# A change to a kernel

A Trainium2 kernel in raw Bass. Each change is traced through the code before it is run; then its result is given, and at the end why.

## The inputs

The reference program's inputs, by name, type and shape:

~~~text
x: float32 [32, 256, 256]
ctx_1024: float32 [32, 256, 256]
itok_BxS2_4_31999: int32 [32, 256]
ctxb_2048x64: float32 [32, 256, 64]
L0_xattn_A: float32 [64, 64]
L0_xattn_Bmat: float32 [256, 64]
L0_xattn_Cmat: float32 [64, 256]
L0_xattn_W_in: float32 [256, 256]
L0_xattn_b_in: float32 [256]
L0_xattn_W_qkv: float32 [768, 256]
L0_xattn_b_qkv: float32 [768]
L0_xattn_W_o: float32 [256, 256]
L0_xattn_b_o: float32 [256]
L0_xattn_W_prog: float32 [256, 64]
L0_xattn_b_prog: float32 [256]
L0_xattn_g1: float32 [256]
L0_xattn_beta1: float32 [256]
L0_xattn_g2: float32 [256]
L0_xattn_beta2: float32 [256]
~~~

## The kernel

This version passes the check below. Parts that the changes do not touch are left out, as marked.

~~~python
from contextlib import ExitStack
import concourse.bass as bass
from concourse import mybir
F32 = mybir.dt.float32
F32R = mybir.dt.float32r
ALU = mybir.AluOpType
ACT = mybir.ActivationFunctionType
AX = mybir.AxisListType
P = 128
EPS = 1e-5
def xattn_seq_kernel(nc, x, ctx_in, itok, probs, A, Bmat, Cmat, W_in, b_in, W_qkv, b_qkv, W_o, b_o,
                     W_prog, b_prog, g1, beta1, g2, beta2, out):
    B, T, H = x.shape
    S = A.shape[0]
    PR = probs.shape[2]
    HD = 32
    NH = H // HD
    NG = H // P
    NJ = P // HD
    NC = T // P
    STACK = 7 * 16
    MR = 3 * HD
    SCALE = float(HD) ** -0.5
    TQ = P // B
    BS = 16
    TO = T // 4
    GB = 4
    NK = TO // BS
    assert 2 * S == P and NK * 2 * GB == B and NK % 2 == 0
    stack = ExitStack()
    with stack:
        def sb(name, shape, dt=F32):
            return stack.enter_context(nc.sbuf_tensor(name, shape, dt))
        def sem(name):
            return stack.enter_context(nc.semaphore(name))
        def sem2(name):
            return [sem(f"{name}{i}") for i in range(2)]
        ident = sb("ident", [P, P])
# ... lines 39 to 42 left out
        wT_hi = sb("wT_hi", [P, NG, 3 * H], F32R)
        wT_lo = sb("wT_lo", [P, NG, 3 * H], F32R)
        woT = sb("woT", [P, NG, H])
# ... lines 46 to 48 left out
        vecs = sb("vecs", [P, 5, NG])
        bqk_perm = sb("bqk_perm", [P, 4])
        bv_nat = sb("bv_nat", [P, NG])
        bqk = sb("bqk", [P, 4])
        bv = sb("bv", [P, NG])
        bu = sb("bu", [P, 1])
        bo = sb("bo", [P, H])
        sel_batch = sb("sel_batch", [P, B])
        prob_part = sb("prob_part", [P, PR])
        prob_meanT = sb("prob_meanT", [PR, B])
        mod_rows = sb("mod_rows", [B, H])
        x_in = sb("x_in", [P, 2, NC, H])
# ... lines 61 to 89 left out
        resid = sb("resid", [P, B, NC, H])
        spare = iter(range(3, B))
        def in_resid(rows, a, width):
            return resid[0:rows, next(spare)].rearrange("p c h -> p (c h)")[:, 0:a * width]\
                .rearrange("p (a w) -> p a w", a=a)
        wqkv_nat = resid[:, 0:3].rearrange("p b c h -> p (b c) h")
        wo_nat = in_resid(P, NG, H)
        win_nat = in_resid(P, NG, H)
        bmat = in_resid(P, NG, S)
        a_twice = in_resid(S, 1, P)
        wprog_nat = in_resid(P, NG, PR)
        bo_row = in_resid(P, 1, H)
        bprog_row = in_resid(B, 1, H)
        yu = sb("yu", [P, T, B])
        yu_free = yu[:].rearrange("p t b -> p (t b)")
        prob_in = yu_free[:, 0:T // TQ * PR]
        wT = yu_free[:, 4096:4096 + NG * 3 * H].rearrange("p (k c) -> p k c", k=NG)
        wu_raw = yu_free[:, 6144:6144 + NG * S].rearrange("p (k s) -> p k s", k=NG)
        wprogT = yu_free[0:PR, 7168:7168 + H]
        ring = cn[:].rearrange("p a c h -> p (a c h)").rearrange("p (t b) -> p t b", b=B)
        yu_stage = xn[:, 0].rearrange("p c h -> p (c h)").rearrange("p (b t) -> p b t", t=TO)
        out_tile = [x_in[:].rearrange("p a c h -> p (a c) h"), c_in[:].rearrange("p a c h -> p (a c) h")]
        unit = [stack.enter_context(nc.psum_tensor(f"unit{i}", [P, NJ, T], F32)) for i in range(2)]
        bank = [stack.enter_context(nc.psum_tensor(f"bank{i}", [P, 2, T], F32)) for i in range(4)]
        bank_x, bank_c = bank[0:2]
        bank_o = bank[2:4]
        mod_dram = nc.dram_tensor("mod_scratch", [B, H], F32).ap()
        weights_in = sem("weights_in")
        wqkv_in = sem("wqkv_in")
        probs_in = sem("probs_in")
        mod_out = sem("mod_out")
        consts_pool = sem("consts_pool")
        consts_dve = sem("consts_dve")
        set_t = sem("set_t")
        set_e = sem("set_e")
        xc_in = sem2("xc_in")
        mod_in = sem2("mod_in")
        stats1_done = sem("stats1_done")
        norm1_done = sem("norm1_done")
        resid_pre = sem("resid_pre")
# ... lines 130 to 178 left out
        def wait(eng, s, value):
            if isinstance(value, int) and value <= 0:
                return
            eng.wait_ge(s, value)
        def wait_apart(eng, s, value):
            if isinstance(value, int) and value <= 0:
                return
            eng.wait_ge(s, value)
            if not isinstance(value, int):
                eng.nop(nofuse=True)
        def slots(eng, one_slot, first=-4):
            for s in range(first, 3):
                one_slot(s, s // 2, s % 2)
            with eng.Fori(1, B // 2 - 3) as i:
                one_slot(2 * i + 1, i, 1)
                one_slot(2 * i + 2, i + 1, 0)
            for s in range(B - 5, B + 2):
                one_slot(s, s // 2, s % 2)
        def has(s, lead):
            return not isinstance(s, int) or 0 <= s + lead < B
        block = stack.enter_context(nc.Block())
        @block.sync
        def _(sp):
            loads = [
                (wo_nat, W_o.rearrange("(r p) h -> p r h", p=P)),
                (win_nat, W_in.rearrange("(r p) h -> p r h", p=P)),
                (bmat, Bmat.rearrange("(r p) s -> p r s", p=P)),
                (a_twice[:, 0, 0:S], A), (a_twice[:, 0, S:P], A),
                (wprog_nat, W_prog.rearrange("(r p) s -> p r s", p=P)),
                (c2[0:S, :], Cmat), (c2[S:P, :], Cmat),
                (bo_row[:, 0], b_o.rearrange("(a h) -> a h", a=1).broadcast_to([P, H])),
                (bprog_row[:, 0], b_prog.rearrange("(a h) -> a h", a=1).broadcast_to([B, H])),
                (bv_nat[:], b_qkv[2 * H:3 * H].rearrange("(g p) -> p g", p=P)),
            ]
            for n, v in enumerate((g1, beta1, g2, beta2, b_in)):
                loads.append((vecs[:, n, :], v.rearrange("(g p) -> p g", p=P)))
            perm = b_qkv[0:2 * H].rearrange("(g j d) -> j d g", j=NJ, d=HD)
            for j in range(NJ):
                loads.append((bqk_perm[j:P:NJ, :], perm[j]))
            assert len(loads) == 20
            def load_xc(b, parity):
                wait_apart(sp, norm1_done, b - 1)
                wait_apart(sp, resid_pre, b - 1)
                sp.dma_start(x_in[:, parity], x[b].rearrange("(c p) h -> p c h", p=P)
                             if isinstance(b, int) else
                             x[bass.ds(b, 1)].rearrange("a (c p) h -> p (a c) h", p=P)).then_inc(xc_in[parity], 16)
                sp.dma_start(c_in[:, parity], ctx_in[b].rearrange("(c p) h -> p c h", p=P)
                             if isinstance(b, int) else
                             ctx_in[bass.ds(b, 1)].rearrange("a (c p) h -> p (a c) h", p=P)).then_inc(xc_in[parity], 16)
            sp.dma_start(wqkv_nat, W_qkv.rearrange("(r p) h -> p r h", p=P)).then_inc(wqkv_in, 16)
            load_xc(0, 0)
            load_xc(1, 1)
            sp.dma_start(prob_in, probs.rearrange("b (k t) s -> (b k) (t s)", k=TQ)).then_inc(probs_in, 16)
            for dst, src in loads:
                sp.dma_start(dst, src, allow_slow_non_contiguous=True).then_inc(weights_in, 16)
            def one_slot(s, pair, parity):
                other = 1 - parity
                if has(s, 4):
                    load_xc(s + 4, parity)
                if isinstance(s, int) and s == 0:
                    sp.wait_ge(set_e, 12)
                    sp.dma_start(mod_dram, mod_rows[:]).then_inc(mod_out, 16)
                    sp.wait_ge(mod_out, 16)
                if has(s, -1):
                    wait_apart(sp, resid_done, s - 2)
                    sp.dma_start(mod_b[:, other, :],
                                 (mod_dram[s - 1:s] if isinstance(s, int) else mod_dram[bass.ds(s - 1, 1)])
                                 .broadcast_to([P, H])).then_inc(mod_in[other], 16)
                if has(s, 1):
                    wait_apart(sp, logit_psum, 4 * s)
                    sp.dma_start(q_stack[other][MR:MR + NH].bitcast(F32).rearrange("p j g (n w) -> p (j g n) w", w=P),
                                 zeros[:].unsqueeze(1).broadcast_to([NH, NJ * NG * T // P, P]))\
                        .then_inc(stack_in[other], 16)
                    for n, (ready, dst) in enumerate(((q_split, q_stack), (k_split, k_stack))):
                        wait_apart(sp, ready, s + 2)
                        for r in range(3):
                            lo = r == (1 if n == 0 else 2)
                            src = (qk_lo if lo else qk_hi)[:, n].bitcast(F32).rearrange("p g t -> p (g t)")
                            sp.dma_start(dst[other][HD * r:HD * r + HD].bitcast(F32)
                                         .rearrange("p j g t -> p j (g t)"), src).then_inc(stack_in[other], 16)
            slots(sp, one_slot, first=-2)
            for c in range(T // TO):
                with sp.Fori(0, NK) as k:
                    for g in range(2):
                        wait_apart(sp, out_done[g], NK * c + k + 2)
                        sp.dma_start(out[bass.ds(2 * GB * k + GB * g, GB), TO * c:TO * c + TO].rearrange("b t h -> t b h"),
                                     out_tile[g][TO * (c % 2):TO * (c % 2) + TO]).then_inc(stored[g], 16)
            for g in range(2):
                sp.wait_ge(stored[g], 16 * (B // (2 * GB) * (T // TO) + 1))
        @block.gpsimd
        def _(pool):
            pool.memset(ident[:], 0.0).then_inc(consts_pool, 1)
            pool.memset(sel_batch[:], 1.0 / T).then_inc(consts_pool, 1)
            pool.wait_ge(consts_pool, 2)
            pool.affine_select(out=ident[:], in_=ident[:], compare_op=ALU.not_equal, fill=1.0, base=0,
                               pattern=[[-1, P]], channel_multiplier=1).then_inc(consts_pool, 1)
            pool.affine_select(out=sel_batch[:], in_=sel_batch[:], compare_op=ALU.is_ge, fill=0.0, base=0,
                               pattern=[[-TQ, B]], channel_multiplier=1).then_inc(consts_pool, 1)
            pool.wait_ge(consts_pool, 4)
            pool.affine_select(out=sel_batch[:], in_=sel_batch[:], compare_op=ALU.is_ge, fill=0.0, base=TQ - 1,
                               pattern=[[TQ, B]], channel_multiplier=-1).then_inc(consts_pool, 1)
            pool.wait_ge(consts_pool, 5)
            pool.memset(neg_max[:], 0.0).then_inc(consts_pool, 1)
            pool.memset(zeros[:], 0.0).then_inc(consts_pool, 1)
            pool.wait_ge(consts_pool, 7)
            for n in range(2):
                pool.tensor_copy(k_stack[n][MR:P], ident[MR:P, MR:MR + NH].rearrange("p (g j) -> p j g", j=NJ)
                                 .unsqueeze(3).broadcast_to([P - MR, NJ, NG, T])).then_inc(consts_pool, 1)
            pool.wait_ge(consts_pool, 9)
            pool.wait_ge(consts_dve, 2)
            def one_slot(s, pair, parity):
                other = 1 - parity
                def take_residual():
                    wait(pool, stats1_done, s + 4)
                    for c in range(NC):
                        dst = resid[:, s + 3, c] if isinstance(s, int) else resid[:, bass.ds(s + 3, 1), c]
                        a = x_in[:, other, c]
                        bb = bo[:]
                        if not isinstance(s, int):
                            a = a.unsqueeze(1)
                            bb = bb.unsqueeze(1)
                        last = pool.tensor_tensor(dst, a, bb, ALU.add)
                    last.then_inc(resid_pre, 1)
                if has(s, 1):
                    for n, (ready, split, hi, lo) in enumerate(((xT_done, x_split, xnT_hi, xnT_lo),
                                                                (cT_done, c_split, cnT_hi, cnT_lo))):
                        wait(pool, ready, s + 2)
                        pool.tensor_tensor(lo[:], qk32[:, n], hi[:].bitcast(F32), ALU.subtract)\
                            .then_inc(split, 1)
                    if has(s, 0):
                        wait(pool, stack_in[parity], STACK * (pair + 1))
                    for n, (ready, split) in enumerate(((q_done, q_split), (k_done, k_split))):
                        wait(pool, ready, s + 2)
                        pool.tensor_tensor(qk_lo[:, n], qk32[:, n], qk_hi[:, n].bitcast(F32), ALU.subtract)\
                            .then_inc(split, 1)
                if has(s, 3) and has(s, -1):
                    take_residual()
                if has(s, -1):
                    wait(pool, x1_done, s)
                    wait(pool, mod_in[other], 16 * (pair + parity))
                    for c in range(NC):
                        dst = resid[:, s - 1, c] if isinstance(s, int) else resid[:, bass.ds(s - 1, 1), c]
                        a, bb = x1[:, c], mod_b[:, other]
                        if not isinstance(s, int):
                            a, bb = a.unsqueeze(1), bb.unsqueeze(1)
                        last = pool.tensor_tensor(dst, a, bb, ALU.add)
                    last.then_inc(resid_done, 1)
                if has(s, -1):
# ... lines 327 to 330 left out
                    for c in range(NC):
                        last = pool.tensor_scalar(xn2[:, c], x1[:, c], nmean2[:, c:c + 1], rstd2[:, c:c + 1],
                                                  ALU.add, ALU.mult)
                    last.then_inc(norm2_done, 1)
                if has(s, 3):
                    wait(pool, stats1_done, s + 4)
                    pool.tensor_tensor(rstd1[:, other], rstd1[:, other], minus_half[:], ALU.pow)\
                        .then_inc(pool_pow1, 1)
                    wait(pool, pool_pow1, s + 4)
                    wait(pool, xT_psum, s + 2)
                    wait_apart(pool, cT_psum, s + 2)
                    for n, (src, dst) in enumerate(((x_in, xn), (c_in, cn))):
                        for c in range(NC):
                            m = 2 * n + c
                            last = pool.tensor_scalar(dst[:, other, c], src[:, other, c],
                                                      nmean1[:, other, m:m + 1], rstd1[:, other, m:m + 1],
                                                      ALU.add, ALU.mult)
                    last.then_inc(norm1_done, 1)
                if has(s, 3) and not has(s, -1):
                    wait(pool, set_e, 13)
                    take_residual()
            slots(pool, one_slot)
            def load_u(k, h):
                wait_apart(pool, z_ready, BS * (k - 1) + 1)
                pool.tensor_copy(ring[S:P, BS * h:BS * h + BS, :], yu[S:P, bass.ds(BS * k, BS), :]).then_inc(u_loaded, 1)
            pool.wait_ge(resid_done, B)
            pool.wait_ge(cT_psum, B)
            pool.wait_ge(u_done, B)
            load_u(0, 0)
            load_u(1, 1)
            with pool.Fori(1, T // (2 * BS)) as i:
                for h in range(2):
                    load_u(2 * i + h, h)
        @block.scalar
        def _(act):
            act.wait_ge(set_e, 13)
            def split_in(s, pair, parity, n, ready, used, done):
                wait(act, ready, s + 2)
                wait(act, used, s + 2)
                if has(s, 0):
                    wait(act, stack_in[parity], STACK * (pair + 1))
                for dst in (qk32, qk_hi):
                    for g in range(NG):
                        last = act.activation(dst[:, n, g], bank_x[:, g], ACT.Identity,
                                              bias=bqk[:, 2 * n + g:2 * n + g + 1])
                last.then_inc(done, 1)
            def one_slot(s, pair, parity):
                other = 1 - parity
                if has(s, 1):
                    wait(act, xT_psum, s + 2)
                    wait(act, q_psum, s + 1)
                    wait(act, q_split, s + 1)
                    act.activation(qk32[:, 0], bank_x[:], ACT.Identity)
                    act.activation(xnT_hi[:], bank_x[:], ACT.Identity).then_inc(xT_done, 1)
                if has(s, -2):
                    wait(act, u_psum, s - 1)
                    dst = yu[S:P, :, s - 2:s - 1] if isinstance(s, int) else yu[S:P, :, bass.ds(s - 2, 1)]
                    act.activation(dst, bank_o[0][S:P, 0, :].unsqueeze(2), ACT.Identity,
                                   bias=bu[S:P, :]).then_inc(u_done, 1)
                if has(s, 1):
                    wait(act, cT_psum, s + 2)
                    wait(act, k_psum, s + 1)
                    wait(act, v_psum, s + 1)
                    wait(act, k_split, s + 1)
                    act.activation(qk32[:, 1], bank_c[:], ACT.Identity)
                    act.activation(cnT_hi[:], bank_c[:], ACT.Identity).then_inc(cT_done, 1)
                    split_in(s, pair, parity, 0, q_psum, x_split, q_done)
                if has(s, 0):
                    wait(act, maxT0_psum, s + 1)
                    act.activation(q_stack[parity][MR:MR + NH, :, :, 0:P].rearrange("p j g t -> p (j g) t"),
                                   unit[0][MR:MR + NH, 0:1, 0:P].broadcast_to([NH, NH, P]), ACT.Identity)\
                        .then_inc(maxT0_done, 1)
                if has(s, 1):
                    wait(act, v_psum, s + 2)
                    wait(act, pv_psum, 4 * s)
                    act.activation(v_sb[:, 1 - parity], bank_c[:], ACT.Identity).then_inc(v_done, 1)
                if has(s, 1):
                    split_in(s, pair, parity, 1, k_psum, c_split, k_done)
                if has(s, 0):
                    for n in range(4):
                        g, c = divmod(n, 2)
                        wait(act, logit_psum, 4 * s + n + 1)
                        wait(act, pv_psum, 4 * s + n - 1)
                        act.activation(probs_exp[n % 2][:], unit[n % 2][:], ACT.Exp,
                                       scale=SCALE).then_inc(exp_done, 1)
                if has(s, -1):
                    wait(act, x2T_psum, s)
                    wait(act, u_psum, s - 1)
                    act.activation(xn2T[:], bank_x[:], ACT.Identity).then_inc(x2T_done, 1)
            slots(act, one_slot)
            act.wait_ge(x2T_done, B)
# ... lines 422 to 431 left out
        def _(dve):
            dve.memset(ones_hd[:], 1.0).then_inc(consts_dve, 1)
            dve.memset(minus_half[:], -0.5)
            dve.memset(rsum[:], 0.0).then_inc(consts_dve, 1)
            for g in range(2):
                dve.memset(count_start[:, 2 * g:2 * g + 1], 0.0).then_inc(out_done[g], 1)
                dve.memset(count_start[:, 2 * g + 1:2 * g + 2], 0.0).then_inc(stored[g], 16)
            dve.memset(count_start[:, 4:5], 0.0).then_inc(ring_free, 2)
            dve.wait_ge(consts_dve, 2)
            for n in range(2):
                dve.tensor_copy(q_stack[n][MR:P].rearrange("p j g t -> p j (g t)"),
                                rsum[MR:P].rearrange("p g t -> p (g t)").unsqueeze(1)
                                .broadcast_to([P - MR, NJ, NG * T])).then_inc(consts_dve, 1)
            def statistics(b, pair, parity):
                wait(dve, xc_in[parity], 32 * (pair + 1))
                wait(dve, stats1_done, b)
                wait(dve, norm1_done, b - 1)
                for n, src in enumerate((x_in, c_in)):
                    for c in range(NC):
                        last = dve.bn_stats(stat1[:, 2 * n + c], src[:, parity, c])
                last.then_inc(dve_stat1, 1)
                wait_apart(dve, dve_stat1, b + 1)
                for m in range(4):
                    last = dve.bn_aggr(mv1[:, parity, m], stat1[:, m])
                last.then_inc(dve_mv1, 1)
                wait(dve, dve_mv1, b + 1)
                dve.tensor_scalar(nmean1[:, parity], mv1[:, parity, :, 0], -1.0, None, ALU.mult)
                dve.tensor_scalar(rstd1[:, parity], mv1[:, parity, :, 1], EPS, None, ALU.add)\
                    .then_inc(stats1_done, 1)
            statistics(0, 0, 0)
            for r in range(6):
                dve.wait_ge(set_t, r // 2 + 1)
                src = (unit[0], unit[1], bank_x)[r // 2]
                flat = (src[:].rearrange("p a b -> p (a b)"))[:, 256 * (r % 2):256 * (r % 2) + 256]
                flat = flat.rearrange("p (k c) -> p k c", k=NG)
                dst = wT[:, :, P * r:P * r + P]
                if r < 4:
                    for k in range(NG):
                        ins = dve.tensor_copy(dst[:, k].rearrange("p (d j) -> p d j", j=NJ),
                                              flat[:, k].rearrange("p (j d) -> p d j", j=NJ))
                else:
                    ins = dve.tensor_copy(dst, flat)
                ins.then_inc(set_e, 1)
            dve.wait_ge(probs_in, 16)
            dve.tensor_reduce(prob_part[:], prob_in.rearrange("p (t s) -> p s t", s=PR), AX.X, ALU.add)\
                .then_inc(consts_dve, 1)
            dve.wait_ge(weights_in, 16 * 20)
            statistics(1, 0, 1)
            dve.wait_ge(set_t, 4)
            for r in range(NG):
                ins = dve.tensor_copy(woT[:, :, P * r:P * r + P],
                                      bank_c[:, r].rearrange("p (k c) -> p k c", k=NG))
            ins.then_inc(set_e, 1)
            dve.wait_ge(set_t, 5)
            dve.tensor_copy(wprogT, bank[2][0:PR, 0, :])
            dve.tensor_copy(aT2[:], bank[2][:, 1, 0:S])
            dve.tensor_copy(wu_raw, bank[3][:, 0, 0:NG * S].rearrange("p (k s) -> p k s", k=NG))
            dve.tensor_copy(prob_meanT[:], bank[3][0:PR, 1, 0:B]).then_inc(set_e, 1)
            dve.wait_ge(set_t, 6)
            dve.tensor_tensor(bqk[:], bank_x[:, 0, 0:4], bqk_perm[:], ALU.add).then_inc(set_e, 1)
            dve.tensor_tensor(bv[:], bank_x[:, 0, 4:6], bv_nat[:], ALU.add).then_inc(set_e, 1)
            dve.tensor_copy(bu[S:P, :], bank_x[S:P, 0, 8:9]).then_inc(set_e, 1)
            dve.wait_ge(set_t, 7)
            dve.tensor_tensor(mod_rows[:], bank[2][0:B, 0, :], bprog_row[:, 0], ALU.add).then_inc(set_e, 1)
            dve.wait_ge(set_t, 8)
            dve.tensor_tensor(bo[:], bank_c[:, 0], bo_row[:, 0], ALU.add).then_inc(set_e, 1)
            for k in range(NG):
                dve.tensor_scalar(wT[:, k], wT[:, k], vecs[:, 0, k:k + 1], None, ALU.mult)
                ins = dve.tensor_scalar(wu[:, k], wu_raw[:, k], vecs[:, 2, k:k + 1], None, ALU.mult)
            ins.then_inc(set_e, 1)
            dve.wait_ge(set_e, 14)
            dve.tensor_copy(wT_hi[:], wT).then_inc(set_e, 1)
            dve.wait_ge(set_e, 15)
            dve.tensor_tensor(wT_lo[:], wT, wT_hi[:].bitcast(F32), ALU.subtract).then_inc(set_e, 1)
            def one_slot(s, pair, parity):
                other = 1 - parity
                def normalise(b, g):
                    wait(dve, pv_psum, 4 * b + 2 * g + 2)
                    if g == 0:
                        wait(dve, y_psum, b)
                    dve.reciprocal(rsum[:, g], bank_o[g][:, 1]).then_inc(rsum_done, 1)
                    wait(dve, rsum_done, 2 * b + g + 1)
                    dve.tensor_tensor(oT[:, g], bank_o[g][:, 0], rsum[:, g], ALU.mult).then_inc(oT_done, 1)
                if has(s, 0):
                    for n in range(4):
                        g, c = divmod(n, 2)
                        wait(dve, score_psum, 4 * s + n + 1)
                        if n == 0:
                            wait(dve, maxT1_psum, s)
                        dve.tensor_reduce(neg_max[:, c, MR + NJ * g:MR + NJ * g + NJ], unit[n % 2][:], AX.X, ALU.max,
                                          negate=True).then_inc(max_done, 1)
                    wait(dve, maxT1_psum, s + 1)
                    dve.tensor_copy(q_stack[parity][MR:MR + NH, :, :, P:T].rearrange("p j g t -> p (j g) t"),
                                    unit[1][MR:MR + NH, 0:1, P:T].broadcast_to([NH, NH, P])).then_inc(maxT1_done, 1)
                if has(s, 4):
                    statistics(s + 4, pair + 2, parity)
                if has(s, -1):
                    wait(dve, y_psum, s)
                    wait(dve, resid_done, s - 1)
                    wait(dve, norm2_done, s - 1)
                    wait(dve, resid_pre, s)
                    if isinstance(s, int):
                        dve.tensor_tensor(x1[:], bank_c[:], resid[:, s - 1], ALU.add).then_inc(x1_done, 1)
                    else:
                        dve.tensor_tensor(x1[:].unsqueeze(1), bank_c[:].unsqueeze(1), resid[:, bass.ds(s - 1, 1)], ALU.add)\
                            .then_inc(x1_done, 1)
                    wait(dve, x1_done, s)
                    for c in range(NC):
                        last = dve.bn_stats(stat2[:, c], x1[:, c])
                    last.then_inc(dve_stat2, 1)
                    wait_apart(dve, dve_stat2, s)
                    for c in range(NC):
                        last = dve.bn_aggr(mv2[:, c], stat2[:, c])
                    last.then_inc(dve_mv2, 1)
                    wait(dve, norm2_done, s - 1)
                    wait_apart(dve, dve_mv2, s)
                    dve.tensor_scalar(nmean2[:], mv2[:, :, 0], -1.0, None, ALU.mult)
                    dve.tensor_scalar(rstd2[:], mv2[:, :, 1], EPS, None, ALU.add).then_inc(stats2_done, 1)
                if has(s, 0):
                    normalise(s, 0)
                    normalise(s, 1)
            slots(dve, one_slot, first=-2)
            def write_back(k, h):
                wait(dve, y_ready, BS * k + BS + 1)
                dve.tensor_copy(yu[0:S, bass.ds(BS * k, BS), :], ring[0:S, BS * h:BS * h + BS, :]).then_inc(ring_free, 1)
            def outputs(c, k):
                q = NK * c + k
                dve.wait_ge(ring_free, NK * (c + 1) + 2)
                dve.tensor_copy(yu_stage, yu[:, TO * c:TO * c + TO, bass.ds(2 * GB * k, 2 * GB)]
                                .rearrange("p t b -> p b t")).then_inc(stage_done, 1)
                rows = slice(TO * (c % 2), TO * (c % 2) + TO)
                for g in range(2):
                    wait_apart(dve, stored[g], 16 * q + 16)
                    wait_apart(dve, out_psum, 2 * q + g + 1)
                    dve.tensor_tensor(out_tile[g][rows], unit[g][rows],
                                      resid[rows, bass.ds(2 * GB * k + GB * g, GB), c // 2], ALU.add)\
                        .then_inc(out_done[g], 1)
# ... lines 569 to 584 left out
        def _(pe):
            pe.wait_ge(consts_pool, 3)
            pe.wait_ge(wqkv_in, 16)
            for r in range(6):
                dst = (unit[0], unit[1], bank_x)[r // 2][:].rearrange("p a b -> p (a b)")
                for k in range(NG):
                    c = 256 * (r % 2) + P * k
                    last = pe.transpose(dst[:, c:c + P], wqkv_nat[:, r, P * k:P * k + P], ident[:])
                if r % 2:
                    last.then_inc(set_t, 1)
            pe.wait_ge(weights_in, 16 * 20)
            for r in range(NG):
                for k in range(NG):
                    last = pe.transpose(bank_c[:, r, P * k:P * k + P], wo_nat[:, r, P * k:P * k + P], ident[:])
            last.then_inc(set_t, 1)
            for r in range(NG):
                pe.transpose(bank[2][0:PR, 0, P * r:P * r + P], wprog_nat[:, r], ident[:])
            pe.transpose(bank[2][:, 1, 0:S], a_twice[:, 0], ident[0:S, 0:S])
            for k in range(NG):
                for m in range(NG):
                    pe.matmul(bank[3][:, 0, S * k:S * k + S], win_nat[:, m, P * k:P * k + P], bmat[:, m],
                              start=(m == 0), stop=(m == NG - 1))
            pe.wait_ge(consts_dve, 5)
            pe.wait_ge(consts_pool, 5)
            pe.matmul(bank[3][0:PR, 1, 0:B], prob_part[:], sel_batch[:], start=True, stop=True).then_inc(set_t, 1)
            pe.wait_ge(set_e, 8)
            for r in range(6):
                for k in range(NG):
                    pe.matmul(bank_x[:, 0, r:r + 1], wT[:, k, P * r:P * r + P], vecs[:, 1, k:k + 1],
                              start=(k == 0), stop=(k == NG - 1))
            for k in range(NG):
                pe.matmul(bank_x[S:P, 0, 8:9], wu_raw[:, k], vecs[:, 3, k:k + 1], start=(k == 0), stop=False)
            for m in range(NG):
                last = pe.matmul(bank_x[S:P, 0, 8:9], bmat[:, m], vecs[:, 4, m:m + 1], start=False, stop=(m == NG - 1))
            last.then_inc(set_t, 1)
            pe.matmul(bank[2][0:B, 0, :], prob_meanT[:], wprogT, start=True, stop=True).then_inc(set_t, 1)
            pe.wait_ge(set_e, 10)
            for k in range(NG):
                last = pe.matmul(bank_c[:, 0], bv[:, k:k + 1].broadcast_to([P, P]), woT[:, k],
                                 start=(k == 0), stop=(k == NG - 1))
            last.then_inc(set_t, 1)
            pe.wait_ge(set_e, 16)
            pe.wait_ge(consts_dve, 4)
            def transposes(src, other, dst):
                for c in range(NC):
                    for k in range(NG):
                        last = pe.transpose(dst[:, k, P * c:P * c + P], src[:, other, c, P * k:P * k + P], ident[:])
                return last
            def product3(bnk, left, right, low_ready, value):
                for n, (a, w) in enumerate(((0, 0), (0, 1), (1, 0))):
                    if a:
                        wait(pe, low_ready, value)
                    for m in range(2):
                        for k in range(NG):
                            last = pe.matmul(bnk[:, m], left(a, w, k, m), right(a, w, k),
                                             start=(n == 0 and m == 0 and k == 0),
                                             stop=(n == 2 and m == 1 and k == NG - 1))
                return last
            def project(n, bnk, src, low_ready, value):
                return product3(bnk, lambda a, w, k, g: (wT_lo if w else wT_hi)[:, k, H * n + P * g:H * n + P * g + P],
                                lambda a, w, k: src[a][:, k], low_ready, value)
            def project_v(low_ready, value):
                return product3(bank_c, lambda a, w, k, c: (cnT_lo if a else cnT_hi)[:, k, P * c:P * c + P],
                                lambda a, w, k: (wT_lo if w else wT_hi)[:, k, 2 * H:3 * H], low_ready, value)
            def one_slot(s, pair, parity):
                other = 1 - parity
                def scores(b, parity, n):
                    g, c = divmod(n, 2)
                    if n < 2:
                        wait(pe, exp_done, 4 * b - 1 + n)
                    else:
                        wait(pe, max_done, 4 * b + n - 1)
                    for j in range(NJ):
                        last = pe.matmul(unit[n % 2][:, j], q_stack[parity][:, j, g, P * c:P * c + P],
                                         k_stack[parity][:, j, g], start=True, stop=True)
                    last.then_inc(score_psum, 1)
                def maxima(c, done):
                    wait(pe, max_done, 4 * s + 3 + c)
                    pe.transpose(unit[c][0:MR + NH, 0, P * c:P * c + P], neg_max[:, c], ident[:]).then_inc(done, 1)
                def logits(n):
                    g, c = divmod(n, 2)
                    if n == 0:
                        wait(pe, maxT0_done, s + 1)
                        wait(pe, maxT1_done, s + 1)
                    elif n > 1:
                        wait(pe, exp_done, 4 * s + n - 1)
                    for j in range(NJ):
                        last = pe.matmul(unit[n % 2][:, j], k_stack[parity][:, j, g, P * c:P * c + P],
                                         q_stack[parity][:, j, g], start=True, stop=True)
                    last.then_inc(logit_psum, 1)
# ... lines 675 to 689 left out
                if has(s, 1):
                    wait(pe, norm1_done, s + 2)
                    wait(pe, k_done, s + 1)
                    wait(pe, x2T_done, s - 1)
                    transposes(xn, other, bank_x).then_inc(xT_psum, 1)
                if has(s, -2):
                    wait(pe, x2T_done, s - 1)
                    wait(pe, oT_done, 2 * s - 1 if has(s, -1) else 2 * B)
                    for k in range(NG):
                        last = pe.matmul(bank_o[0][S:P, 0, :], wu[:, k], xn2T[:, k], start=(k == 0), stop=(k == NG - 1))
                    last.then_inc(u_psum, 1)
                if has(s, 1):
                    wait(pe, v_done, s + 1)
                    wait(pe, x1_done, s - 1)
                    transposes(cn, other, bank_c).then_inc(cT_psum, 1)
                if has(s, 0):
                    scores(s, parity, 2)
                if has(s, 1):
                    wait(pe, xT_done, s + 2)
                    project(0, bank_x, (xnT_hi, xnT_lo), x_split, s + 2).then_inc(q_psum, 1)
                if has(s, 0):
                    scores(s, parity, 3)
# ... lines 712 to 717 left out
                if has(s, 1):
                    wait(pe, q_done, s + 2)
                    project(1, bank_x, (cnT_hi, cnT_lo), c_split, s + 2).then_inc(k_psum, 1)
                if has(s, 0):
                    logits(0)
# ... lines 723 to 741 left out
                if has(s, -1):
                    wait(pe, norm2_done, s)
                    if has(s, 1):
                        wait(pe, k_done, s + 2)
                    else:
                        wait(pe, x2T_done, s - 1)
                    for c in range(NC):
                        for k in range(NG):
                            last = pe.transpose(bank_x[:, k, P * c:P * c + P], xn2[:, c, P * k:P * k + P], ident[:])
                    last.then_inc(x2T_psum, 1)
                if has(s, 1):
                    wait(pe, stack_in[other], STACK * (pair + parity + 1))
                    scores(s + 1, other, 0)
                    scores(s + 1, other, 1)
            slots(pe, one_slot)
            def output(c, k, n):
                q, g = NK * c + k, n // GB
                if n == 0:
                    pe.wait_ge(stage_done, q + 1)
                if n % GB == 0:
                    pe.wait_ge(out_done[g], q + 1)
                prod = pe.matmul(unit[g][TO * (c % 2):TO * (c % 2) + TO, n % GB], yu_stage[:, n], c2[:],
                                 start=True, stop=True)
                if n % GB == GB - 1:
                    prod.then_inc(out_psum, 1)
            for c in range(T // TO):
                with pe.Fori(0, NK // 2) as i:
                    for h in range(2):
                        k = 2 * i + h
                        pe.wait_ge(u_loaded, NK * c + k + 1)
                        for j in range(BS):
                            pe.wait_ge(y_ready, TO * c + BS * k + j + 1)
                            pe.matmul(bank[j % 2][0:S, 0, 0:B], aT2[:], ring[:, (BS * h + j - 1) % (2 * BS), :],
                                      start=True, stop=True).then_inc(z_ready, 1)
                            if c > 0 and j >= BS - 2 * GB:
                                output(c - 1, k, j - (BS - 2 * GB))
# ... lines 778 to 780 left out
_INS = ["x", "ctx_1024", "itok_BxS2_4_31999", "ctxb_2048x64", "L0_xattn_A", "L0_xattn_Bmat", "L0_xattn_Cmat",
        "L0_xattn_W_in", "L0_xattn_b_in", "L0_xattn_W_qkv", "L0_xattn_b_qkv", "L0_xattn_W_o", "L0_xattn_b_o",
        "L0_xattn_W_prog", "L0_xattn_b_prog", "L0_xattn_g1", "L0_xattn_beta1", "L0_xattn_g2", "L0_xattn_beta2"]
def kernel(**inputs):
# ... lines 785 to 790 left out
    for name in _INS:
        a = np.ascontiguousarray(inputs[name])
        arrays[f"in_{name}"] = a
        args.append(nc.dram_tensor(f"in_{name}", a.shape, mb.dt.from_np(a.dtype), kind="ExternalInput").ap())
    out = nc.dram_tensor("out_0", inputs["x"].shape, mb.dt.float32, kind="ExternalOutput").ap()
# ... lines 796 to 799 left out
~~~

## The check

Each version is built for the chip and then run in the instruction-level simulator with its race detector on. The run must end, and the outputs must be finite and agree with the reference within bounds. A version can fail by a data race, a semaphore race, a deadlock, NaN or inf, wrong values, a read of memory that it has not written, or a refusal by the build. The simulator fills memory that was never written with NaN and refuses most reads of bytes that still belong to an earlier tile.

## Change 1, to the kernel above

~~~diff
--- before.py
+++ after.py
@@ -116,7 +116,11 @@
         mod_dram = nc.dram_tensor("mod_scratch", [B, H], F32).ap()
         weights_in = sem("weights_in")
         wqkv_in = sem("wqkv_in")
+        vecs_in = sem("vecs_in")
         probs_in = sem("probs_in")
+        w_ready = sem("w_ready")
+        bias_psum = sem("bias_psum")
+        bias_ready = sem("bias_ready")
         mod_out = sem("mod_out")
         consts_pool = sem("consts_pool")
         consts_dve = sem("consts_dve")
@@ -208,14 +212,14 @@
                 (c2[0:S, :], Cmat), (c2[S:P, :], Cmat),
                 (bo_row[:, 0], b_o.rearrange("(a h) -> a h", a=1).broadcast_to([P, H])),
                 (bprog_row[:, 0], b_prog.rearrange("(a h) -> a h", a=1).broadcast_to([B, H])),
-                (bv_nat[:], b_qkv[2 * H:3 * H].rearrange("(g p) -> p g", p=P)),
             ]
+            early = [(bv_nat[:], b_qkv[2 * H:3 * H].rearrange("(g p) -> p g", p=P))]
             for n, v in enumerate((g1, beta1, g2, beta2, b_in)):
-                loads.append((vecs[:, n, :], v.rearrange("(g p) -> p g", p=P)))
+                early.append((vecs[:, n, :], v.rearrange("(g p) -> p g", p=P)))
             perm = b_qkv[0:2 * H].rearrange("(g j d) -> j d g", j=NJ, d=HD)
             for j in range(NJ):
-                loads.append((bqk_perm[j:P:NJ, :], perm[j]))
-            assert len(loads) == 20
+                early.append((bqk_perm[j:P:NJ, :], perm[j]))
+            assert len(early) == 10 and len(loads) == 10
             def load_xc(b, parity):
                 wait_apart(sp, norm1_done, b - 1)
                 wait_apart(sp, resid_pre, b - 1)
@@ -227,16 +231,18 @@
                              ctx_in[bass.ds(b, 1)].rearrange("a (c p) h -> p (a c) h", p=P)).then_inc(xc_in[parity], 16)
             sp.dma_start(wqkv_nat, W_qkv.rearrange("(r p) h -> p r h", p=P)).then_inc(wqkv_in, 16)
             load_xc(0, 0)
+            for dst, src in early:
+                sp.dma_start(dst, src, allow_slow_non_contiguous=True).then_inc(vecs_in, 16)
             load_xc(1, 1)
             sp.dma_start(prob_in, probs.rearrange("b (k t) s -> (b k) (t s)", k=TQ)).then_inc(probs_in, 16)
             for dst, src in loads:
                 sp.dma_start(dst, src, allow_slow_non_contiguous=True).then_inc(weights_in, 16)
             def one_slot(s, pair, parity):
                 other = 1 - parity
-                if has(s, 4):
+                if has(s, 4) and not (isinstance(s, int) and s < 0):
                     load_xc(s + 4, parity)
                 if isinstance(s, int) and s == 0:
-                    sp.wait_ge(set_e, 12)
+                    sp.wait_ge(set_e, 10)
                     sp.dma_start(mod_dram, mod_rows[:]).then_inc(mod_out, 16)
                     sp.wait_ge(mod_out, 16)
                 if has(s, -1):
@@ -256,7 +262,10 @@
                             src = (qk_lo if lo else qk_hi)[:, n].bitcast(F32).rearrange("p g t -> p (g t)")
                             sp.dma_start(dst[other][HD * r:HD * r + HD].bitcast(F32)
                                          .rearrange("p j g t -> p j (g t)"), src).then_inc(stack_in[other], 16)
-            slots(sp, one_slot, first=-2)
+                if isinstance(s, int) and s == -1:
+                    load_xc(2, 0)
+                    load_xc(3, 1)
+            slots(sp, one_slot, first=-1)
             for c in range(T // TO):
                 with sp.Fori(0, NK) as k:
                     for g in range(2):
@@ -288,13 +297,13 @@
             pool.wait_ge(consts_dve, 2)
             def one_slot(s, pair, parity):
                 other = 1 - parity
-                def take_residual():
-                    wait(pool, stats1_done, s + 4)
+                def take_residual(b, buf):
+                    wait(pool, stats1_done, b + 1)
                     for c in range(NC):
-                        dst = resid[:, s + 3, c] if isinstance(s, int) else resid[:, bass.ds(s + 3, 1), c]
-                        a = x_in[:, other, c]
+                        dst = resid[:, b, c] if isinstance(b, int) else resid[:, bass.ds(b, 1), c]
+                        a = x_in[:, buf, c]
                         bb = bo[:]
-                        if not isinstance(s, int):
+                        if not isinstance(b, int):
                             a = a.unsqueeze(1)
                             bb = bb.unsqueeze(1)
                         last = pool.tensor_tensor(dst, a, bb, ALU.add)
@@ -311,8 +320,15 @@
                         wait(pool, ready, s + 2)
                         pool.tensor_tensor(qk_lo[:, n], qk32[:, n], qk_hi[:, n].bitcast(F32), ALU.subtract)\
                             .then_inc(split, 1)
-                if has(s, 3) and has(s, -1):
-                    take_residual()
+                if isinstance(s, int) and s == -1:
+                    pool.wait_ge(set_e, 11)
+                    take_residual(0, 0)
+                    take_residual(1, 1)
+                elif isinstance(s, int) and s == 0:
+                    take_residual(2, 0)
+                    take_residual(3, 1)
+                elif has(s, 3) and has(s, 0):
+                    take_residual(s + 3, other)
                 if has(s, -1):
                     wait(pool, x1_done, s)
                     wait(pool, mod_in[other], 16 * (pair + parity))
@@ -346,9 +362,6 @@
                                                       nmean1[:, other, m:m + 1], rstd1[:, other, m:m + 1],
                                                       ALU.add, ALU.mult)
                     last.then_inc(norm1_done, 1)
-                if has(s, 3) and not has(s, -1):
-                    wait(pool, set_e, 13)
-                    take_residual()
             slots(pool, one_slot)
             def load_u(k, h):
                 wait_apart(pool, z_ready, BS * (k - 1) + 1)
@@ -363,7 +376,7 @@
                     load_u(2 * i + h, h)
         @block.scalar
         def _(act):
-            act.wait_ge(set_e, 13)
+            act.wait_ge(bias_ready, 2)
             def split_in(s, pair, parity, n, ready, used, done):
                 wait(act, ready, s + 2)
                 wait(act, used, s + 2)
@@ -472,15 +485,25 @@
                 else:
                     ins = dve.tensor_copy(dst, flat)
                 ins.then_inc(set_e, 1)
+            dve.wait_ge(vecs_in, 16 * 10)
+            for k in range(NG):
+                dve.tensor_scalar(wT_hi[:, k], wT[:, k], vecs[:, 0, k:k + 1], None, ALU.mult).then_inc(w_ready, 1)
+            dve.wait_ge(w_ready, NG)
+            for k in range(NG):
+                dve.scalar_tensor_tensor(wT_lo[:, k], wT[:, k], vecs[:, 0, k:k + 1], wT_hi[:, k].bitcast(F32),
+                                         ALU.mult, ALU.subtract).then_inc(w_ready, 1)
+            dve.wait_ge(bias_psum, 1)
+            dve.tensor_tensor(bqk[:], bank[3][:, 0, 0:4], bqk_perm[:], ALU.add).then_inc(bias_ready, 1)
+            dve.tensor_tensor(bv[:], bank[3][:, 0, 4:6], bv_nat[:], ALU.add).then_inc(bias_ready, 1)
+            statistics(1, 0, 1)
             dve.wait_ge(probs_in, 16)
             dve.tensor_reduce(prob_part[:], prob_in.rearrange("p (t s) -> p s t", s=PR), AX.X, ALU.add)\
                 .then_inc(consts_dve, 1)
-            dve.wait_ge(weights_in, 16 * 20)
-            statistics(1, 0, 1)
+            dve.wait_ge(weights_in, 16 * 10)
             dve.wait_ge(set_t, 4)
             for r in range(NG):
                 ins = dve.tensor_copy(woT[:, :, P * r:P * r + P],
-                                      bank_c[:, r].rearrange("p (k c) -> p k c", k=NG))
+                                      unit[0][:, r].rearrange("p (k c) -> p k c", k=NG))
             ins.then_inc(set_e, 1)
             dve.wait_ge(set_t, 5)
             dve.tensor_copy(wprogT, bank[2][0:PR, 0, :])
@@ -488,21 +511,14 @@
             dve.tensor_copy(wu_raw, bank[3][:, 0, 0:NG * S].rearrange("p (k s) -> p k s", k=NG))
             dve.tensor_copy(prob_meanT[:], bank[3][0:PR, 1, 0:B]).then_inc(set_e, 1)
             dve.wait_ge(set_t, 6)
-            dve.tensor_tensor(bqk[:], bank_x[:, 0, 0:4], bqk_perm[:], ALU.add).then_inc(set_e, 1)
-            dve.tensor_tensor(bv[:], bank_x[:, 0, 4:6], bv_nat[:], ALU.add).then_inc(set_e, 1)
-            dve.tensor_copy(bu[S:P, :], bank_x[S:P, 0, 8:9]).then_inc(set_e, 1)
+            dve.tensor_copy(bu[S:P, :], unit[1][S:P, 0, 0:1]).then_inc(set_e, 1)
             dve.wait_ge(set_t, 7)
             dve.tensor_tensor(mod_rows[:], bank[2][0:B, 0, :], bprog_row[:, 0], ALU.add).then_inc(set_e, 1)
             dve.wait_ge(set_t, 8)
-            dve.tensor_tensor(bo[:], bank_c[:, 0], bo_row[:, 0], ALU.add).then_inc(set_e, 1)
+            dve.tensor_tensor(bo[:], unit[1][:, 2], bo_row[:, 0], ALU.add).then_inc(set_e, 1)
             for k in range(NG):
-                dve.tensor_scalar(wT[:, k], wT[:, k], vecs[:, 0, k:k + 1], None, ALU.mult)
                 ins = dve.tensor_scalar(wu[:, k], wu_raw[:, k], vecs[:, 2, k:k + 1], None, ALU.mult)
             ins.then_inc(set_e, 1)
-            dve.wait_ge(set_e, 14)
-            dve.tensor_copy(wT_hi[:], wT).then_inc(set_e, 1)
-            dve.wait_ge(set_e, 15)
-            dve.tensor_tensor(wT_lo[:], wT, wT_hi[:].bitcast(F32), ALU.subtract).then_inc(set_e, 1)
             def one_slot(s, pair, parity):
                 other = 1 - parity
                 def normalise(b, g):
@@ -592,39 +608,46 @@
                     last = pe.transpose(dst[:, c:c + P], wqkv_nat[:, r, P * k:P * k + P], ident[:])
                 if r % 2:
                     last.then_inc(set_t, 1)
-            pe.wait_ge(weights_in, 16 * 20)
-            for r in range(NG):
-                for k in range(NG):
-                    last = pe.transpose(bank_c[:, r, P * k:P * k + P], wo_nat[:, r, P * k:P * k + P], ident[:])
-            last.then_inc(set_t, 1)
-            for r in range(NG):
-                pe.transpose(bank[2][0:PR, 0, P * r:P * r + P], wprog_nat[:, r], ident[:])
-            pe.transpose(bank[2][:, 1, 0:S], a_twice[:, 0], ident[0:S, 0:S])
-            for k in range(NG):
-                for m in range(NG):
-                    pe.matmul(bank[3][:, 0, S * k:S * k + S], win_nat[:, m, P * k:P * k + P], bmat[:, m],
-                              start=(m == 0), stop=(m == NG - 1))
-            pe.wait_ge(consts_dve, 5)
-            pe.wait_ge(consts_pool, 5)
-            pe.matmul(bank[3][0:PR, 1, 0:B], prob_part[:], sel_batch[:], start=True, stop=True).then_inc(set_t, 1)
-            pe.wait_ge(set_e, 8)
+            pe.wait_ge(set_e, 6)
+            pe.wait_ge(vecs_in, 16 * 10)
             for r in range(6):
                 for k in range(NG):
-                    pe.matmul(bank_x[:, 0, r:r + 1], wT[:, k, P * r:P * r + P], vecs[:, 1, k:k + 1],
-                              start=(k == 0), stop=(k == NG - 1))
-            for k in range(NG):
-                pe.matmul(bank_x[S:P, 0, 8:9], wu_raw[:, k], vecs[:, 3, k:k + 1], start=(k == 0), stop=False)
-            for m in range(NG):
-                last = pe.matmul(bank_x[S:P, 0, 8:9], bmat[:, m], vecs[:, 4, m:m + 1], start=False, stop=(m == NG - 1))
-            last.then_inc(set_t, 1)
-            pe.matmul(bank[2][0:B, 0, :], prob_meanT[:], wprogT, start=True, stop=True).then_inc(set_t, 1)
-            pe.wait_ge(set_e, 10)
-            for k in range(NG):
-                last = pe.matmul(bank_c[:, 0], bv[:, k:k + 1].broadcast_to([P, P]), woT[:, k],
-                                 start=(k == 0), stop=(k == NG - 1))
-            last.then_inc(set_t, 1)
-            pe.wait_ge(set_e, 16)
+                    last = pe.matmul(bank[3][:, 0, r:r + 1], wT[:, k, P * r:P * r + P], vecs[:, 1, k:k + 1],
+                                     start=(k == 0), stop=(k == NG - 1))
+            last.then_inc(bias_psum, 1)
+            pe.wait_ge(w_ready, 2 * NG)
             pe.wait_ge(consts_dve, 4)
+            def setup_rest():
+                pe.wait_ge(weights_in, 16 * 10)
+                for r in range(NG):
+                    for k in range(NG):
+                        last = pe.transpose(unit[0][:, r, P * k:P * k + P], wo_nat[:, r, P * k:P * k + P], ident[:])
+                last.then_inc(set_t, 1)
+                for r in range(NG):
+                    pe.transpose(bank[2][0:PR, 0, P * r:P * r + P], wprog_nat[:, r], ident[:])
+                pe.transpose(bank[2][:, 1, 0:S], a_twice[:, 0], ident[0:S, 0:S])
+                pe.wait_ge(bias_ready, 2)
+                for k in range(NG):
+                    for m in range(NG):
+                        pe.matmul(bank[3][:, 0, S * k:S * k + S], win_nat[:, m, P * k:P * k + P], bmat[:, m],
+                                  start=(m == 0), stop=(m == NG - 1))
+                pe.wait_ge(consts_dve, 5)
+                pe.wait_ge(consts_pool, 5)
+                pe.matmul(bank[3][0:PR, 1, 0:B], prob_part[:], sel_batch[:], start=True, stop=True)\
+                    .then_inc(set_t, 1)
+                pe.wait_ge(set_e, 8)
+                for k in range(NG):
+                    pe.matmul(unit[1][S:P, 0, 0:1], wu_raw[:, k], vecs[:, 3, k:k + 1], start=(k == 0), stop=False)
+                for m in range(NG):
+                    last = pe.matmul(unit[1][S:P, 0, 0:1], bmat[:, m], vecs[:, 4, m:m + 1],
+                                     start=False, stop=(m == NG - 1))
+                last.then_inc(set_t, 1)
+                pe.matmul(bank[2][0:B, 0, :], prob_meanT[:], wprogT, start=True, stop=True).then_inc(set_t, 1)
+                for k in range(NG):
+                    last = pe.matmul(unit[1][:, 2], bv[:, k:k + 1].broadcast_to([P, P]), woT[:, k],
+                                     start=(k == 0), stop=(k == NG - 1))
+                last.then_inc(set_t, 1)
+                pe.wait_ge(set_e, 12)
             def transposes(src, other, dst):
                 for c in range(NC):
                     for k in range(NG):
@@ -749,6 +772,8 @@
                         for k in range(NG):
                             last = pe.transpose(bank_x[:, k, P * c:P * c + P], xn2[:, c, P * k:P * k + P], ident[:])
                     last.then_inc(x2T_psum, 1)
+                if isinstance(s, int) and s == -1:
+                    setup_rest()
                 if has(s, 1):
                     wait(pe, stack_in[other], STACK * (pair + parity + 1))
                     scores(s + 1, other, 0)
~~~

### Trace

Step 1, inventory in diff order.
- Semaphores `vecs_in`, `w_ready`, `bias_psum` and `bias_ready` are added.
- SP loads: `loads` splits into `early` (10 DMAs on `vecs_in`: bv_nat, vecs, bqk_perm) and `loads` (10 DMAs on `weights_in`).
- SP slots start at -1. `load_xc(2, 0)` and `load_xc(3, 1)` move to the end of slot -1, and the mod wait becomes set_e 10.
- Pool: `take_residual(b, buf)` runs for batches 0 and 1 in slot -1 behind set_e 11, for 2 and 3 in slot 0, and for s+3 from slot 1. The tail call is removed.
- ACT's first wait becomes `bias_ready` 2.
- DVE computes wT_hi and wT_lo straight after the six wT copies, then bqk and bv from bank[3]. statistics(1) moves. The woT source becomes unit[0], and bu and bo come from unit[1]. The old wT scaling, the wT_hi copy, the wT_lo subtract and the waits on set_e 14 and 15 go.
- PE: the bias matmuls go to bank[3] before the slots. The rest becomes `setup_rest()`, called near the end of slot -1.

Step 2, counts. The shapes are P=128, T=H=256, B=32, NG=NC=2, NJ=4, S=64. set_e now runs: wT copies 1..6, woT 7, prob_meanT 8, bu 9, mod_rows 10, bo 11, wu 12. SP's wait for 10 names mod_rows, Pool's wait for 11 names bo, and PE's wait for 12 names wu. set_t runs 3 from the transposes, then 4 woT, 5 prob mean, 6 bu, 7 mod, 8 bo, which are the values DVE waits for. `early` holds 1+5+4 = 10 DMAs, and both users wait for 160, the full total. `weights_in` likewise totals 160. These agree.

Step 3, can the moved setup deadlock? PE reaches `setup_rest` after its slot -1 projections, and those need norm1_done 1 and work by ACT and Pool. Pool gets norm1_done 1 in slot -3 from statistics(0). In slot -2 it needs stats1_done 2, from statistics(1), which DVE runs after `bias_psum` 1 and before any set_t 4 wait. Pool's slot -1 splits come before `pool.wait_ge(set_e, 11)`. PE's `setup_rest` therefore feeds DVE, DVE gives 11, and Pool goes on. SP issues the slot -1 stack DMAs, which need only q_split and k_split at 1, before `load_xc(2, 0)` asks for resid_pre 1. DVE's statistics(2) comes after its setup. No cycle appears in the printed lines; part of PE's one_slot is left out.

Step 4, x_in reuse. `load_xc(2, 0)` waits norm1_done 1 and resid_pre 1, so batch 0 is still in buffer 0 at `take_residual(0, 0)`. `load_xc(3, 1)` waits for 2 and 2. At slot 0, `load_xc(4, 0)` waits for 3 and 3, after `take_residual(2, 0)`. At slot 1, `load_xc(5, 1)` waits for 4 and 4. A middle slot 10 takes batch 13 from buffer other=1, and the last is batch 31 at slot 28, also buffer 1. Does slot 0 of SP block Pool? `take_residual(2, 0)` needs q_done 2 and k_done 2, which depend on stack_in[0] at 112, issued in slot -1. It proceeds.

Step 5, resid as scratch. resid[0:3] is wqkv_nat, and slots 3..9 hold wo_nat through bprog_row. The first residual write follows set_e 11. By then DVE has seen set_t 8, and bo_row was read by the instruction that gives 11. bmat's last matmul precedes set_t 6. The scratch is closed.

Step 6, PSUM. The bias matmuls use bank[3], and `setup_rest` overwrites it only behind `pe.wait_ge(bias_ready, 2)`. unit[0][:, 0:2] is one 2 KiB bank, and its old contents were read by set_e 6, awaited by PE. unit[1] row 0 and row 2 lie in different banks, so DVE's bu read does not meet the bo matmul. bank[2]'s mod matmul follows set_e 8, after DVE's reads. scores(0) follows set_e 12. The one-column groups in bank[3] are completed one at a time, so each `start` clears only the bits of finished groups. No conflict arises here.

Step 7, operands of the new DVE work. `scalar_tensor_tensor` computes wT*g1 - wT_hi with both tensor inputs and the pointer scalar in SBUF at partition 0, so the quadrant hazard is absent. wT_hi is read only after `dve.wait_ge(w_ready, NG)`, where NG = 2 and only the two wT_hi instructions have incremented. PE's `pe.wait_ge(w_ready, 2 * NG)` covers all four. vecs is covered by `vecs_in` 160.

Step 8, who orders the read of wT itself? The writes are DVE's own copies: at r=5, `ins = dve.tensor_copy(dst, flat)` writes wT[:, :, 640:768] and gives set_e 6. The next instructions are:
`dve.wait_ge(vecs_in, 16 * 10)`
`dve.tensor_scalar(wT_hi[:, k], wT[:, k], vecs[:, 0, k:k + 1], ...)`.
At k=0 the second reads columns 0:768 of wT[:, 0], which include the 128 columns just written. Does some wait carry the completion of the copies? `vecs_in` is raised only by SP DMAs issued after load_xc(0, 0), whose waits are skipped; none of them depends on set_e. DVE never waits for set_e 6 here; only PE does. `dve.wait_ge(w_ready, NG)` comes after the first readers. `bias_psum`, which PE raises after set_e 6, is awaited by DVE only after all four w_ready instructions. So nothing orders the write before the read except queue position.

Step 9, is queue position enough on VectorE? The Trainium skill's page "VectorE: DVE Perf Modes" says the DRAIN does not make a same-engine read after write safe: without a semaphore, a following op reading the tail of a tile just written saw its last columns stale. That fits this access: the tail of wT[:, 0] is the newest write. The kernel orders its other such pairs: `wait(dve, dve_mv1, b + 1)` before mv1 is read, and `wait(dve, rsum_done, ...)` before rsum. In the earlier version the first DVE read of wT came after set_t 6, which PE raised only after waiting for set_e 8, so the copies were proven complete. The move took that proof away. Nothing closes this suspicion; it is a read-after-write race on SBUF bytes in yu.

Step 10, remaining places. ACT's first use of bqk follows bias_ready 2. bu is used in slot 2 after u_psum, which lies behind PE's set_e 12. The bo matmul reads bv behind bias_ready 2 and woT behind set_e 8. ACT's first write into yu in slot 2 comes after all readers of wT, wu_raw and prob_in. These hold.

Step 11, weighing. The deadlock, residual, PSUM and count questions closed. The unordered pair of step 8 exists on every schedule and is met during setup, before any output value could differ. Its values may even come out right in a simulator, but the race detector is expected to report the VectorE read of wT against the r=5 copy. The forecast is a data race.

Verdict before the run: it fails with a data race (chance of passing: 6 in 100).

### Result

The version failed with a data race.

~~~text
RaceCondition: Single-core race (core 0)
READ(yu) without proper synchronization with prior op WRITE(yu) which is DVE instruction #21, but this READ is only synchronized with DVE instructions through #18.
Prior Instruction I-1561 : DVE TensorCopy wait:S[set_t]>=1 out=[dt.float32@yu_set+4096:[[8192, 128], [1, 128]]] in=[dt.float32@unit0_set:[[1024, 128], [1, 32], [32, 4]]] 
Current Instruction I-1577 : DVE TensorScalarPtr wait:S[vecs_in]>=160 out=[dt.float32r@wT_hi_set:[[1536, 128], [1, 768]]] in=[dt.float32@yu_set+4096:[[8192, 128], [1, 768]], dt.float32@vecs_set:[[10, 128], [1, 1]]] op0=AluOpType.mult reverse0=False op1=AluOpType.bypass reverse1=False apply_transpose=False is_tensor_scalar_addr=False is_scalar_tensor_tensor=False is_tensor_tensor_scan=False negate_second_output=False  update:S[w_ready]++1
~~~

## Trying a fix

Step 8 names it: I-1577 reads 768 floats at yu+4096, and I-1561 is the r=0 copy, DVE #21, past the proven #18. DVE needs set_e 6. The same slip: SP's slot -1 zeros DMA lost its wait for Pool's memset and DVE's q_stack copies.

~~~diff
--- before.py
+++ after.py
@@ -266,4 +266,6 @@
                     load_xc(2, 0)
                     load_xc(3, 1)
+            sp.wait_ge(consts_pool, 9)
+            sp.wait_ge(consts_dve, 4)
             slots(sp, one_slot, first=-1)
             for c in range(T // TO):
@@ -486,4 +488,5 @@
                     ins = dve.tensor_copy(dst, flat)
                 ins.then_inc(set_e, 1)
+            dve.wait_ge(set_e, 6)
             dve.wait_ge(vecs_in, 16 * 10)
             for k in range(NG):
~~~

The wait for set_e 6 proves all wT copies before both scaled reads. The SP waits prove `zeros` and both q_stack fills before the first stack DMA; neither Pool nor DVE needs SP's slots to reach those counts, and later increments follow the counted ones in engine order. The setup moved behind `setup_rest` may still hide an unordered pair or a deadlock in left-out lines of PE's slot, but the printed counts agree, so a pass is more likely than not. Chance of passing: 82 in 100.

The patched version passed the check.

The pass confirms that the two additions together close the reported race and leave no deadlock; the patched version was not run on a chip. They cure the faults and keep the early setup. `consts_pool` 9 also covers Pool's two `k_stack` copies, which the zeros DMA does not touch; 7 would do. The SP waits were not tested alone, so the run does not prove them necessary.

## Why change 1 failed

The deciding rule comes from the message and from the skill page on VectorE: queue order does not make a same-engine read after write safe. Before the change, DVE's first read of wT followed set_t 6, which PE raised after set_e 8.

Harm on a chip is unclear. The page measured stale data in the tail of the write just before, and says one intervening op removed it. Other copies stand between the named pair.

The trace in hindsight. The forecast of the trace was right. Step 8 decided it, by finding that `vecs_in` carries no completion of the copies.

Step 11 is false in "against the r=5 copy": the message names r=0, k=0. Step 9 is false in "the tail of wT[:, 0] is the newest write": the r=5 copy covers both k, so the newest columns are `wT[:, 1]`, 640:768. That copy comes directly before the first multiply, but its tail is read one instruction later.

Step 3 is false in "need only q_split and k_split at 1". The zeros DMA comes first, and its `logit_psum` value is 4 * (-1) = -4, so it waits for nothing. Before the change, `load_xc(2, 0)` stood ahead of it in slot -2 and waited for norm1_done 1 and resid_pre 1, which lay behind Pool's memset of `zeros` and DVE's fill of `q_stack`. The patched version restores that order with `consts_pool` 9 and `consts_dve` 4; the message does not show this fault.

Step 3's deadlock check rested partly on left-out PE lines.

To carry over. When a reader moves ahead of a wait on another engine, check whether that wait also proved the same engine's earlier writes complete. When a slot or load is dropped from a queue's start, check what its waits ordered for the DMA that now comes first.
